# A change to a kernel

A Trainium2 kernel in raw Bass. Each change is traced through the code before it is run; then its result is given, and at the end why.

## The inputs

From the reference program:

~~~python
kernel_name = 'mk_adaln_d1_jaxref_r8_660649'
_drawn_inputs = setup_inputs
def setup_inputs(seed: int=0):
    np.random.seed(seed)
    _w = jnp.asarray
    def _L0_attn_setup():
        import jax, jax.numpy as jnp
        import numpy as np
        B, L, C = (4, 128, 128)
        H = 8
        D = C // H
        MAX_SAMPLES = 32
        HALF_S = MAX_SAMPLES // 2
        S = 2 * HALF_S + 1
        K = 64
        MAX_FREQ = 16.0
        MIN_FREQ = 1.0
        def _silu(v):
            return v * jax.nn.sigmoid(v)
        key = jax.random.key(seed)
        ks = jax.random.split(key, 6)
        x = jax.random.normal(ks[0], (B, L, C), dtype=jnp.float32)
        wave_w = jax.random.normal(ks[1], (2 * H, C), dtype=jnp.float32) * 0.02
        wave_b = jnp.zeros((2 * H,), dtype=jnp.float32)
        kernel_w = jax.random.normal(ks[2], (H * K, C), dtype=jnp.float32) * (0.1 / np.sqrt(C))
        kernel_b = jnp.zeros((H * K,), dtype=jnp.float32)
        out_w = jax.random.normal(ks[3], (C, C), dtype=jnp.float32) * (0.1 / np.sqrt(C))
        return {'x': x, 'wave_w': wave_w, 'wave_b': wave_b, 'kernel_w': kernel_w, 'kernel_b': kernel_b, 'out_w': out_w}
    _L0_attn_in = _L0_attn_setup()
    def _L0_ffn_setup():
        import jax, jax.numpy as jnp
        import numpy as np
        TOP_K = 2
        key = jax.random.key(seed)
        ks = jax.random.split(key, 5)
        B, S, H, E = (2, 128, 128, 8)
        return {'hidden_states': jax.random.normal(ks[0], (B, S, H), dtype=jnp.float32), 'router_w': jax.random.normal(ks[1], (E, H), dtype=jnp.float32) * 0.02, 'router_b': jax.random.normal(ks[2], (E,), dtype=jnp.float32) * 0.02, 'expert_w': jax.random.normal(ks[3], (E, H, H), dtype=jnp.float32) * 0.02, 'expert_b': jax.random.normal(ks[4], (E, H), dtype=jnp.float32) * 0.02}
    _L0_ffn_in = _L0_ffn_setup()
    _L0_c = _w((lambda *s: np.random.randn(*s).astype(np.float32) * 0.05)(16, 128))
    _L0_wmod = _w((lambda *s: np.random.randn(*s).astype(np.float32) * 0.05)(128, 6 * 128) * 128 ** (-0.5))
    _d = {'L0_attn_x': _L0_attn_in['x'], 'L0_attn_wave_w': _L0_attn_in['wave_w'], 'L0_attn_wave_b': _L0_attn_in['wave_b'], 'L0_attn_kernel_w': _L0_attn_in['kernel_w'], 'L0_attn_kernel_b': _L0_attn_in['kernel_b'], 'L0_attn_out_w': _L0_attn_in['out_w'], 'L0_ffn_router_w': _L0_ffn_in['router_w'], 'L0_ffn_router_b': _L0_ffn_in['router_b'], 'L0_ffn_expert_w': _L0_ffn_in['expert_w'], 'L0_ffn_expert_b': _L0_ffn_in['expert_b'], 'L0_c': _L0_c, 'L0_wmod': _L0_wmod}
    _x0 = _d['L0_attn_x']
    _d['L0_attn_x'] = jax.random.normal(jax.random.fold_in(jax.random.key(seed), 1), (16, 256, 128), dtype=_x0.dtype)
    del _x0
    return _d
def setup_inputs(seed=0):
    import zlib
    import numpy as np
    out = dict(_drawn_inputs(seed))
    spreads = {'L0_attn_wave_b': (0.0, 0.8), 'L0_attn_kernel_b': (0.0, 0.8)}
    factors = {'L0_attn_wave_w': 8.0,
     'L0_attn_kernel_w': 8.0,
     'L0_attn_out_w': 8.0,
     'L0_ffn_router_b': 2.758,
     'L0_ffn_expert_b': 8.0}
    for name, (base, spread) in spreads.items():
        noise = np.random.default_rng([zlib.crc32(name.encode()), seed]).standard_normal(out[name].shape)
        drawn = base * np.exp(spread * noise) if base else spread * noise
        out[name] = jnp.asarray(drawn.astype(out[name].dtype))
    for name, factor in factors.items():
        out[name] = (out[name] * factor).astype(out[name].dtype)
    return out
~~~

## The kernel

This version passes the check below. Parts that the changes do not touch are left out, as marked.

~~~python
from contextlib import ExitStack
import numpy as np
import concourse.bass as bass
from concourse import mybir
ALU = mybir.AluOpType
ACT = mybir.ActivationFunctionType
AX = mybir.AxisListType
F32 = mybir.dt.float32
BF16 = mybir.dt.bfloat16
I16 = mybir.dt.int16
P = 128
B, L, C = 16, 256, 128
LT = L // P
H, D = 8, 16
S, HALF = 33, 16
E = 8
EM = E - 1
EPS = 1e-5
NP = 3
NW = H * S
HG = 3
NG = -(-H // HG)
UNITS = ((0, 1),) + tuple((i, 2) for i in range(1, B - 1, 2)) + ((B - 1, 1),)
NU = len(UNITS)
BT = 2 * LT
BLK = 6
NB = -(-L // BLK)
SHIFT = 28
STAGES = ((5, 0, 9), (4, 12, 45), (3, 4, 50), (2, 0, 46), (1, 0, 44), (0, 0, 43))
NGRID = 50
WIDE = 64
ROWS = H + 1
RW = ROWS * S
MW = NB * BLK
OVER = MW - L
AW = MW + OVER
END, FAR = 19, 10
FREQ_MID, FREQ_T = 8.5, 7.5
PHASE = 16.0
ROUND = 12582912.0
def constants():
# ... lines 42 to 51 left out
    c["ends"] = np.broadcast_to(np.tile(ends, BT).reshape(1, -1), (P, BT * 2 * END)).astype(np.float32)
    p = np.arange(P, dtype=np.float32)
    c["lcol"] = np.stack([P + p if bt % LT else L - 1 - p for bt in range(BT)], axis=1)
    c["erow"] = np.broadcast_to(np.tile(np.arange(E, dtype=np.float32), NP), (P, NP * E)).copy()
    c["pmask"] = (np.arange(NP * E)[:, None] // E == np.arange(NP)[None, :]).astype(np.float32)
# ... lines 57 to 59 left out
PACKS = {
# ... lines 61 to 68 left out
def build(nc, t):
    ctx = ExitStack()
    with ctx:
        def sb(name, shape, dt=F32):
            return ctx.enter_context(nc.sbuf_tensor(name, shape, dt))
        def bank(name):
            return ctx.enter_context(nc.psum_tensor(name, [P, 512], F32))
        def sem(name):
            return ctx.enter_context(nc.semaphore(name))
        packs, at = {}, {}
        for pack, (rows, columns) in PACKS.items():
            if pack in ("proj", "bias"):
                continue
            packs[pack] = sb(pack, [rows, sum(n for _, n in columns)])
            c0 = 0
            for name, n in columns:
                at[name] = packs[pack][:, c0:c0 + n]
                c0 += n
        ident, xrow, off, lcol, erow = (at[n] for n in ("ident", "xrow", "off", "lcol", "erow"))
        ends = at["ends"].rearrange("p (a s) -> p a s", s=2 * END)
# ... lines 89 to 98 left out
        ebt = sb("ebt", [NP * E, 2, C], BF16); ebp = sb("ebp", [NP * E, C], BF16)
        sel = sb("sel", [NP * E, EM, P], BF16)
        warm = sb("warm", [P, 512], BF16)
        cT = sb("cT", [P, B]); scT = sb("scT", [P, B])
# ... lines 103 to 113 left out
        T = [sb(f"T{i}", [P, BT, ROWS, WIDE]) for i in range(2)]
# ... lines 115 to 118 left out
        mask = sb("mask", [P, len(STAGES), BT, NGRID], I16)
        lpe = sb("lpe", [P, BT, 2])
        fe = sb("fe", [P, BT, 2 * END]); kap = sb("kap", [P, BT, 2, END])
        prodN = sb("prodN", [P, BT, H, END]); prodF = sb("prodF", [P, BT, H, FAR]); endw = sb("endw", [P, BT, 2, H])
        c = sb("c", [P, BT, MW])
        AT = sb("AT", [P, BT, H, AW])
        A = [sb(f"A{i}", [P, LT, H, L]) for i in range(2)]
        aoT = sb("aoT", [P, BT * P])
        y = sb("y", [P, BT * P])
        st2 = sb("st2", [P, BT, 6]); mv2 = sb("mv2", [P, BT, 2])
        sum2 = sb("sum2", [P, BT]); sq2 = sb("sq2", [P, BT]); ve2 = sb("ve2", [P, BT]); rs2 = sb("rs2", [P, BT])
        mu2 = sb("mu2", [P, BT]); nm2 = sb("nm2", [P, BT])
        xn2 = sb("xn2", [P, BT, C])
        h2T = sb("h2T", [P, BT * P]); h2L = sb("h2L", [P, L])
        lg = sb("lg", [P, BT, E]); top = sb("top", [P, BT, E]); topi = sb("topi", [P, BT, E], mybir.dt.uint32)
        hit = sb("hit", [P, BT, 2, NP * E], BF16); ident16 = sb("ident16", [P, P], BF16);
        mkT = sb("mkT", [NP * E, BT * P], BF16); mkL = sb("mkL", [NP * E, L], BF16)
        mkb = [sb(f"mkb{i}", [P, EM, BT * P], BF16) for i in range(2)]
        hm = [sb(f"hm{i}", [P, EM, L]) for i in range(2)]
        moeT = sb("moeT", [P, BT * P])
        scratch = nc.dram_tensor("mask_rows", (2, EM, BT * P), BF16, kind="Internal").ap()
        pT = [bank("pT0"), bank("pT1")]
        pR = [bank("pR0"), bank("pR1")]
        pX = bank("pX")
        pY = bank("pY")
        pE = bank("pE")
        pL = bank("pL")
        d_c = sem("d_c"); d_wmod = [sem(f"d_wmod{i}") for i in range(2)]; d_first = sem("d_first"); d_early = sem("d_early"); d_late = sem("d_late"); d_kb = sem("d_kb")
        d_proj = sem("d_proj"); d_bits = sem("d_bits"); d_exp = sem("d_exp")
        d_x = [sem(f"d_x{i}") for i in range(NU)]
        d_mk = sem("d_mk"); d_mkb = [sem(f"d_mkb{i}") for i in range(2)]
        d_out = sem("d_out")
        g_zero = sem("g_zero"); a_zero = sem("a_zero"); a_id = sem("a_id"); v_zero = sem("v_zero")
        v_kbp = sem("v_kbp"); v_ebp = sem("v_ebp"); v_modT = sem("v_modT"); v_gate = sem("v_gate")
        a_silc = sem("a_silc"); t_mod = sem("t_mod")
        v_bs1 = sem("v_bs1"); v_mv1 = sem("v_mv1"); v_ve1 = sem("v_ve1")
        a_sum1 = sem("a_sum1"); a_mu1 = sem("a_mu1"); a_sq1 = sem("a_sq1"); g_ve1 = sem("g_ve1"); g_rs1 = sem("g_rs1"); a_xn1 = sem("a_xn1")
        v_bs2 = sem("v_bs2"); v_mv2 = sem("v_mv2"); v_ve2 = sem("v_ve2")
        a_mu2 = sem("a_mu2"); a_sq2 = sem("a_sq2"); g_ve2 = sem("g_ve2"); g_rs2 = sem("g_rs2"); a_xn2 = sem("a_xn2")
        v_we = sem("v_we"); g_nm1 = sem("g_nm1"); g_nm2 = sem("g_nm2")
        t_xT = sem("t_xT"); a_hT = sem("a_hT"); t_hb = sem("t_hb"); a_hs = sem("a_hs")
        t_row = sem("t_row"); a_row = sem("a_row"); a_th = sem("a_th")
        v_sum = sem("v_sum"); v_f = sem("v_f"); v_fp = sem("v_fp"); v_inv = sem("v_inv"); v_lin = sem("v_lin"); a_u = sem("a_u"); a_uR = sem("a_uR")
        v_eI = sem("v_eI"); v_sc = sem("v_sc"); v_sf = sem("v_sf"); v_near = sem("v_near")
        v_mask = sem("v_mask"); v_lpe = sem("v_lpe"); v_fe = sem("v_fe"); v_pe = sem("v_pe"); v_kap = sem("v_kap")
        a_abs = sem("a_abs"); a_c = sem("a_c"); v_prod = sem("v_prod")
        v_net = sem("v_net"); v_mult = sem("v_mult"); v_end = sem("v_end"); v_endw = sem("v_endw")
        t_A = sem("t_A"); a_A = sem("a_A"); t_ao = sem("t_ao"); a_ao = sem("a_ao"); t_y = sem("t_y"); a_y = sem("a_y")
        a_g = sem("a_g"); t_g = sem("t_g"); v_x2 = sem("v_x2")
        t_x2T = sem("t_x2T"); a_h2T = sem("a_h2T"); t_lg = sem("t_lg"); v_lg = sem("v_lg")
        v_top = sem("v_top"); v_topi = sem("v_topi"); v_hit = sem("v_hit");
        t_mk = sem("t_mk"); a_mk = sem("a_mk"); t_mb = sem("t_mb"); v_hm = sem("v_hm")
        t_moe = sem("t_moe"); a_moe = sem("a_moe"); t_out = sem("t_out"); v_out = sem("v_out")
        block = ctx.enter_context(nc.Block())
        N_ZERO = 5
        LAST = NU - 1
        LATE = NU - 2
        EARLY = 2
        def spread(ap, shape, axis):
            return ap.unsqueeze(axis).to_broadcast(shape)
        def run(i, lag, stage, *args):
            if 0 <= i + lag < NU:
                stage(i + lag, *args)
        def second(i, lag, stage, *args):
            if 0 <= i + lag < NU and UNITS[i + lag][1] == 2:
                stage(i + lag, *args)
        def before(n):
            return UNITS[n][0] if n < NU else B
        def tiles(n):
            return LT * UNITS[n][1]
        def of_x(n):
            return x[:, LT * before(n):LT * before(n) + tiles(n), :]
        def rows_of(name, n):
            i0, ni = UNITS[n]
            return t[name][i0:i0 + ni].rearrange("b (t p) c -> p (b t) c", p=P)
        def moe_bank(n):
            return pY if n == LATE else pE
        def h2T_of(n):
            return h2L if n == LAST else h2T
        def mkT_of(n):
            return mkL if n == LAST else mkT
        def four_banks(k):
            return (pT[0], pT[1], pR[0], pR[1])[k % 4]
        def late_image(n, b):
            return before(n) + b - before(LATE)
        def masked_before(img):
            return img + 3 * max(img - before(LATE), 0)
        def scale_of(k, n, b):
            return modT[:, k, before(n) + b:before(n) + b + 1]
# ... lines 208 to 211 left out
        def cells_of(bt):
            return AT[:, bt, :, MW - 1::-1] if bt % LT == 0 else AT[:, bt, :, OVER:AW]
        @block.sync
        def _(sp):
            def load_x(n):
                sp.dma_start(of_x(n), rows_of("x", n)).then_inc(d_x[n], 16)
            load_x(0)
            sp.dma_start(packs["first"][:, :], t["first"]).then_inc(d_first, 16)
            sp.dma_start(proj[:, 0:NW + H], t["proj"][:, 0:NW + H]).then_inc(d_proj, 16)
            sp.dma_start(proj[:, NW + H:NW + 2 * H], t["proj"][:, NW + 32:NW + 40]).then_inc(d_proj, 16)
            load_x(1)
            sp.dma_start(packs["early"][:, :], t["early"]).then_inc(d_early, 16)
            sp.dma_start(bits[:, :, :], t["bits"].rearrange("p (k j) -> p k j", j=NGRID)).then_inc(d_bits, 16)
            sp.dma_start(packs["experts"][:, :], t["experts"]).then_inc(d_exp, 16)
            sp.wait_ge(a_hT, 1)
            load_x(2)
            sp.dma_start(packs["late"][:, :], t["late"]).then_inc(d_late, 16)
            sp.dma_start(rb[:, :], t["rb"].rearrange("(a e) -> a e", a=1).to_broadcast([P, E])).then_inc(d_late, 16)
            for n in range(3, NU):
                load_x(n)
            def masks(n):
                if n >= LATE:
                    return
                w = tiles(n) * P
                sp.wait_ge(a_mk, n + 1)
                if n >= 2:
                    sp.wait_ge(d_mkb[n % 2], 16 * (n // 2))
                sp.dma_start(scratch[n % 2][:, 0:w], mkT[0:EM, 0:w]).then_inc(d_mk, 16)
                sp.wait_ge(d_mk, 16 * (n + 1))
                if n >= 2:
                    sp.wait_ge(v_hm, before(n - 1))
                sp.dma_start(mkb[n % 2][:, :, 0:w], spread(scratch[n % 2][:, 0:w], [P, EM, w], 0)).then_inc(d_mkb[n % 2], 16)
            def store(n):
                sp.wait_ge(v_out, n + 1)
                sp.dma_start(rows_of("out", n), of_x(n)).then_inc(d_out, 16)
            for i in range(-2, NU + 2):
                run(i, -1, masks)
                run(i, -2, store)
            sp.wait_ge(d_out, 16 * NU)
        @block.gpsimd
        def _(pool):
            nc.gpsimd.memset(mhalf[:, :], -0.5).then_inc(g_zero, 1)
            nc.gpsimd.memset(proj[:, NW + 2 * H:RW], 0.0).then_inc(g_zero, 1)
            nc.gpsimd.memset(kbl[:, NW + 2 * H:RW], 0.0).then_inc(g_zero, 1)
            for i in range(2):
                nc.gpsimd.memset(hs[i][:, :, :, :], 0.0).then_inc(g_zero, 1)
            pool.wait_ge(g_zero, 1)
            def variance(w, sq, ve, done, count):
                nc.gpsimd.tensor_scalar(ve[:, 0:w], sq[:, 0:w], 1.0 / C, EPS, ALU.mult, ALU.add).then_inc(done, 1)
                pool.wait_ge(done, count)
            def rstd(n, ve, rs, out, mu, nm, last):
                w = tiles(n)
                nc.gpsimd.tensor_tensor(rs[:, 0:w], ve[:, 0:w], mhalf[:, 0:w], ALU.pow).then_inc(out, 1)
                pool.wait_ge(out, n + 1)
                nc.gpsimd.tensor_tensor(nm[:, 0:w], mu[:, 0:w], rs[:, 0:w], ALU.mult).then_inc(last, 1)
            def rstd1(n):
                if n > 0:
                    pool.wait_ge(a_xn1, n)
                if n < EARLY:
                    pool.wait_ge(v_ve1, n + 1)
                else:
                    pool.wait_ge(a_sq1, n - EARLY + 1)
                    variance(tiles(n), sq1, ve1, g_ve1, n - EARLY + 1)
                rstd(n, ve1, rs1, g_rs1, mu1, nm1, g_nm1)
            def rstd2(n):
                if n > 0:
                    pool.wait_ge(a_xn2, n)
                if n < LATE:
                    pool.wait_ge(a_sq2, n + 1)
                    variance(tiles(n), sq2, ve2, g_ve2, n + 1)
                else:
                    pool.wait_ge(v_ve2, n - LATE + 1)
                rstd(n, ve2, rs2, g_rs2, mu2, nm2, g_nm2)
            for i in range(-2, NU + 2):
                run(i, -1, rstd2)
                run(i, 2, rstd1)
        @block.scalar
        def _(act):
# ... lines 290 to 295 left out
            act.dma_start(wmod[:, 2 * C:6 * C], t["wmod"][:, 2 * C:6 * C]).then_inc(d_wmod[1], 16)
            def squares(n, junk, total, mu, meant, count, sq, done):
                w = tiles(n)
                nc.scalar.activation(mu[:, 0:w], total[:, 0:w], ACT.Copy, scale=-1.0 / C).then_inc(meant, 1)
                act.wait_ge(meant, count)
                for bt in range(w):
# ... lines 302 to 318 left out
            def stats2(n):
                act.wait_ge(v_x2, n + 1)
                if n > 0:
                    act.wait_ge(t_x2T, n)
                    act.wait_ge(g_nm2, n)
                squares(n, xn2, sum2, mu2, a_mu2, n + 1, sq2, a_sq2)
            def clear(bt):
                nc.scalar.activation(T[1][:, bt, :, :], spread(warm[:, 0:WIDE], [P, ROWS, WIDE], 1), ACT.Copy).then_inc(a_zero, 1)
            def normal(n, ready, xn, rs, nm, done):
                act.wait_ge(ready, n + 1)
# ... lines 329 to 337 left out
            def norm2(n):
                if n >= LATE:
                    act.wait_ge(t_x2T, n)
                normal(n, g_nm2, xn2, rs2, nm2, a_xn2)
# ... lines 342 to 372 left out
            def front_wave(n):
# ... lines 374 to 376 left out
                for q in range(LT):
                    own = slice(q, tiles(n), LT)
                    c0, c1 = (SHIFT, SHIFT + H) if q else (SHIFT + S - H, SHIFT + S - 2 * H)
                    nc.scalar.activation(th[:, own, 0, :], T[n % 2][:, own, H, c0:c0 + H], ACT.Tanh, scale=0.5)
                    ins = nc.scalar.activation(th[:, own, 1, :], T[n % 2][:, own, H, c1:c1 + H], ACT.Tanh,
                                               scale=1.0 if q else -1.0)
                ins.then_inc(a_th, 1)
            def front_u(n):
# ... lines 385 to 404 left out
            def front_fall(n):
                w = tiles(n)
                act.wait_ge(a_abs, BLK * (n + 1))
                nc.scalar.activation(c[:, 0:w, :], c[:, 0:w, :], ACT.Relu, bias=1.0, scale=-1.0).then_inc(a_c, 1)
            def mid_A(n, b, halves=(0, 1)):
                img = before(n) + b
                if n > 0:
                    act.wait_ge(t_ao, before(n - 1) + min(b, UNITS[n - 1][1] - 1) + 1)
                for m in halves:
                    for j in range(H // 2):
                        k = 4 * m + j
                        act.wait_ge(t_A, 8 * img + k + 1)
                        nc.scalar.activation(A[b][:, m, 2 * j:2 * j + 2, :].rearrange("p h l -> p (h l)"), four_banks(k)[:, :],
                                             ACT.Copy).then_inc(a_A, 1)
            def mid_ao(n):
                w = tiles(n) * P
                act.wait_ge(t_ao, before(n + 1))
                if n > 0:
                    act.wait_ge(t_y, n)
                nc.scalar.activation(aoT[:, 0:w], pY[:, 0:w], ACT.Copy).then_inc(a_ao, 1)
            def mid_y(n):
                w = tiles(n) * P
                act.wait_ge(t_y, n + 1)
                if n > 0:
                    act.wait_ge(t_g, n)
                nc.scalar.activation(y[:, 0:w], pY[:, 0:w], ACT.Silu).then_inc(a_y, 1)
            def mid_gate(n):
                if n == 0:
                    act.wait_ge(v_gate, 3)
                act.wait_ge(a_y, n + 1)
                for b in range(UNITS[n][1]):
                    nc.scalar.activation(y[:, b * L:(b + 1) * L], y[:, b * L:(b + 1) * L], ACT.Copy,
                                         scale=scale_of(2, n, b)).then_inc(a_g, 1)
            def back_h2T(n):
                act.wait_ge(t_x2T, n + 1)
                if n == 0:
                    act.wait_ge(v_modT, 4)
                if n > 0 and n != LAST:
                    act.wait_ge(v_hm, before(n))
                    act.wait_ge(t_lg, n)
                for b in range(UNITS[n][1]):
                    nc.scalar.activation(h2T_of(n)[:, b * L:(b + 1) * L], pX[:, b * L:(b + 1) * L], ACT.Identity,
                                         bias=scale_of(3, n, b), scale=scale_of(4, n, b)).then_inc(a_h2T, 1)
            def back_mk(n):
                w = tiles(n) * P
                act.wait_ge(t_mk, n + 1)
                if 0 < n < LAST:
                    act.wait_ge(t_moe, before(n))
                    act.wait_ge(d_mk, 16 * n)
                nc.scalar.activation(mkT_of(n)[:, 0:w], pL[0:NP * E, 0:w], ACT.Copy).then_inc(a_mk, 1)
            def back_moe(n):
                if n > 0:
                    act.wait_ge(t_out, n)
                act.wait_ge(t_moe, before(n + 1))
                for b in range(UNITS[n][1]):
                    nc.scalar.activation(moeT[:, b * L:(b + 1) * L], moe_bank(n)[:, b * L:(b + 1) * L], ACT.Copy,
                                         scale=scale_of(5, n, b)).then_inc(a_moe, 1)
            for i in range(-2, LAST):
                second(i, -1, mid_A, 1)
                run(i, 1, front_hT)
                if i == -1:
                    clear(1)
                    clear(2)
                run(i, 0, front_c, 0, 1)
                run(i, -1, mid_ao)
                run(i, 0, front_c, 1, 2)
                run(i, 1, front_row, 0)
                run(i, 0, front_c, 2, 3)
                run(i, -1, mid_y)
                run(i, -1, mid_gate)
                run(i, 1, front_row, 1)
                run(i, 0, front_c, 3, BLK)
                run(i, 1, front_row, 2)
                run(i, 1, front_row, 3)
                run(i, 1, front_wave)
                if i == -1:
                    clear(3)
                    act.wait_ge(d_first, 16)
                    nc.scalar.activation(ident16[:, :], ident, ACT.Copy).then_inc(a_id, 1)
                run(i, -1, stats2)
                run(i, 0, front_fall)
                if i >= 0:
                    run(i, 1, front_hs)
                run(i, -1, norm2)
                run(i, 2, sums1)
                run(i, -1, back_h2T)
                run(i, 1, front_u)
                if i < 0:
                    run(i, 1, front_hs)
                run(i, 2, squares1)
                run(i, -2, back_moe)
                run(i, 0, mid_A, 0)
                run(i, -1, back_mk)
                run(i, 2, norm1)
                if i == -2:
                    act.wait_ge(v_zero, 1)
                    clear(0)
            mid_A(LATE, 1)
            front_c(LAST, 0, BLK)
            mid_ao(LATE)
            front_fall(LAST)
            mid_y(LATE)
            mid_gate(LATE)
            mid_A(LAST, 0)
            norm2(LATE)
            mid_ao(LAST)
            back_h2T(LATE)
            mid_y(LAST)
            mid_gate(LAST)
            back_mk(LATE)
            back_moe(LATE - 1)
            norm2(LAST)
            back_h2T(LAST)
            back_mk(LAST)
            back_moe(LATE)
            back_moe(LAST)
        @block.vector
        def _(dve):
            def parts_of(x_, rest, parts, done):
                nc.vector.tensor_copy(parts[:, 0, :], x_).then_inc(done, 1)
                dve.wait_ge(done, 1)
                nc.vector.tensor_tensor(rest, x_, parts[:, 0, :], ALU.subtract).then_inc(done, 1)
                dve.wait_ge(done, 2)
                nc.vector.tensor_copy(parts[:, 1, :], rest).then_inc(done, 1)
                dve.wait_ge(done, 3)
                nc.vector.tensor_tensor(parts[:, 2, :], rest, parts[:, 1, :], ALU.subtract).then_inc(done, 1)
            def on_partitions(parts, sums_, out, of_part, done):
                dve.wait_ge(done, 4)
                nc.vector.tensor_scalar(sums_[:, 0, :], parts[:, 0, :], of_part[:, 0:1], None, ALU.mult).then_inc(done, 1)
                dve.wait_ge(done, 5)
                nc.vector.scalar_tensor_tensor(sums_[:, 1, :], parts[:, 1, :], of_part[:, 1:2], sums_[:, 0, :],
                                               ALU.mult, ALU.add).then_inc(done, 1)
                dve.wait_ge(done, 6)
                nc.vector.scalar_tensor_tensor(out, parts[:, 2, :], of_part[:, 2:3], sums_[:, 1, :],
                                               ALU.mult, ALU.add).then_inc(done, 1)
            def start():
                nc.vector.memset(warm[:, :], 0.0).then_inc(v_zero, 1)
                nc.vector.memset(one[:, :], 1.0).then_inc(v_zero, 1)
                nc.vector.memset(T[0][:, :, :, :], 0.0).then_inc(v_zero, 1)
            def projection_parts():
                dve.wait_ge(d_kb, 32)
                dve.wait_ge(g_zero, 3)
                parts_of(kbl[:, :], kbr[:, :], kbs, v_kbp)
            def projection_rows():
                dve.wait_ge(d_first, 16)
                on_partitions(kbs, kbt, kbp[:, :], ident[0:NP, 0:NP], v_kbp)
# ... lines 551 to 554 left out
            def selectors():
                nc.vector.tensor_copy(sel[:, :, :], spread(ident[0:NP * E, 0:EM], [NP * E, EM, P], 2)).then_inc(v_ebp, 1)
            def expert_weights():
                dve.wait_ge(d_late, 32)
                nc.vector.tensor_tensor(weT[:, 0:EM, :], weT[:, 0:EM, :], spread(weT[:, EM, :], [P, EM, C], 1),
                                        ALU.subtract).then_inc(v_we, 1)
                dve.wait_ge(v_we, 1)
                nc.vector.tensor_scalar(weT[:, EM, :], weT[:, EM, :], 2.0, None, ALU.mult).then_inc(v_we, 1)
            def modulation(part):
                ks = slice(0, 2) if part == 0 else slice(2, 6)
                dve.wait_ge(t_mod, part + 1)
                nc.vector.tensor_copy(modT[:, ks, :].rearrange("p k b -> p (k b)"),
# ... lines 567 to 593 left out
            def stats2(n):
                w = tiles(n)
                dve.wait_ge(v_x2, n + 1)
                for bt in range(w):
                    ins = nc.vector.bn_stats(st2[:, bt, :], of_x(n)[:, bt, :])
                ins.then_inc(v_bs2, 1)
                dve.wait_ge(v_bs2, n - LATE + 1)
                for bt in range(w):
                    ins = nc.vector.bn_aggr(mv2[:, bt, :], st2[:, bt, :])
                ins.then_inc(v_mv2, 1)
                dve.wait_ge(v_mv2, n - LATE + 1)
                dve.wait_ge(g_nm2, n)
                nc.vector.tensor_scalar(mu2[:, 0:w], mv2[:, 0:w, 0], -1.0, None, ALU.mult)
                nc.vector.tensor_scalar(ve2[:, 0:w], mv2[:, 0:w, 1], EPS, None, ALU.add).then_inc(v_ve2, 1)
            def line(n):
# ... lines 609 to 623 left out
                nc.vector.scalar_tensor_tensor(nlf[:, 0:w], lp[:, 0:w], -1.0, invf[:, 0:w], ALU.mult, ALU.mult).then_inc(v_lin, 1)
                nc.vector.tensor_tensor(fe[:, 0:w, :], spread(f[:, 0:w], [P, w, 2 * END], 2), ends[:, 0:w, :],
                                        ALU.mult).then_inc(v_fe, 1)
            def both(n):
                return fe[:, 0:tiles(n), :].rearrange("p a (e s) -> p a e s", e=2)
            def past_ends(n):
# ... lines 630 to 632 left out
                nc.vector.tensor_tensor(both(n), both(n),
                                        spread(lpe[:, 0:w, :], [P, w, 2, END], 3), ALU.add).then_inc(v_pe, 1)
            def ends_of(n):
                dve.wait_ge(v_pe, n + 1)
                nc.vector.tensor_scalar(kap[:, 0:tiles(n), :, :], both(n), 0.0, 1.0, ALU.max, ALU.min).then_inc(v_kap, 1)
# ... lines 638 to 645 left out
            def stage_masks(n):
# ... lines 647 to 650 left out
                dve.wait_ge(v_eI, n + 1)
                nc.vector.tensor_tensor(mask[:, :, 0:w, :], spread(eI[:, 0:w, :], [P, nk, w, NGRID], 1),
                                        spread(bits[:, :, :], [P, nk, w, NGRID], 2), ALU.bitwise_and).then_inc(v_mask, 1)
            def offset(n):
                w = tiles(n)
# ... lines 656 to 658 left out
            def cells_from(n):
                w = tiles(n)
                dve.wait_ge(v_sf, n + 1)
                if n > 0:
                    dve.wait_ge(a_abs, BLK * n)
                nc.vector.tensor_tensor(near[:, 0:w, :], sf[:, 0:w, :], spread(f[:, 0:w], [P, w, NB], 2),
                                        ALU.mult).then_inc(v_near, 1)
            def network(n, stages):
                for k in stages:
                    bit, j0, j1 = STAGES[k]
                    if k == 0:
                        dve.wait_ge(v_mask, n + 1)
                        dve.wait_ge(v_prod, 2 * (n + 1))
                    else:
                        dve.wait_ge(v_net, len(STAGES) * n + k)
                    w = tiles(n)
                    rows = T[n % 2][:, 0:w, 0:H, :]
                    nc.vector.copy_predicated(rows[:, :, :, j0:j1],
                                              spread(mask[:, k, 0:w, j0:j1], [P, w, H, j1 - j0], 2),
                                              rows[:, :, :, j0 + (1 << bit):j1 + (1 << bit)]).then_inc(v_net, 1)
            def product(n, far):
# ... lines 680 to 682 left out
                w = tiles(n)
                prod, side, c0, count = ((prodN, 1, SHIFT + S - END, END), (prodF, 0, SHIFT, FAR))[far]
                nc.vector.tensor_tensor(prod[:, 0:w, :, :], T[n % 2][:, 0:w, 0:H, c0:c0 + count],
                                        spread(kap[:, 0:w, side, 0:count], [P, w, H, count], 2), ALU.mult).then_inc(v_prod, 1)
            def sum_ends(n, far):
                w = tiles(n)
                dve.wait_ge(v_prod, 2 * (n + 1))
                if n > 0:
                    dve.wait_ge(v_end, before(n))
                cells = endw[:, 0:w, :, :].rearrange("p (b t) e h -> p b (t e) h", t=LT)
                own, prod = ((slice(0, 4, 3), prodN), (slice(1, 3), prodF))[far]
                src = prod[:, 0:w, :, :].rearrange("p (b t) h s -> p b t h s", t=LT)
                nc.vector.tensor_reduce(cells[:, :, own, :], src, AX.X, ALU.add).then_inc(v_endw, 1)
            def spread_out(n, bt):
                b = bt // LT
                if bt == 0:
                    dve.wait_ge(v_net, len(STAGES) * (n + 1))
                    dve.wait_ge(a_c, n + 1)
                if n > 0 and bt % LT == 0:
                    dve.wait_ge(t_A, 8 * (before(n - 1) + min(b, UNITS[n - 1][1] - 1) + 1))
                nc.vector.tensor_tensor(
                    cells_of(bt).rearrange("p h (j r) -> p h j r", r=BLK),
                    spread(T[n % 2][:, bt, 0:H, 0:NB], [P, H, NB, BLK], 3),
                    spread(c[:, bt, :].rearrange("p (j r) -> p j r", r=BLK), [P, H, NB, BLK], 1),
                    ALU.mult).then_inc(v_mult, 1)
            def set_ends(n, b):
                dve.wait_ge(v_mult, LT * (before(n) + b + 1))
                dve.wait_ge(v_endw, 2 * (n + 1))
                nc.vector.tensor_copy(AT[:, 2 * b:2 * b + 2, :, OVER:AW:L - 1],
                                      endw[:, 2 * b:2 * b + 2, :, :].rearrange("p t e h -> p t h e")).then_inc(v_end, 1)
            def residual(n):
                dve.wait_ge(t_g, n + 1)
                if n > 0:
                    dve.wait_ge(a_mu2, min(n, LATE))
                for bt in range(tiles(n)):
                    ins = nc.vector.scalar_tensor_tensor(of_x(n)[:, bt, :], pY[:, bt * C:(bt + 1) * C], 1.0, of_x(n)[:, bt, :],
                                                         ALU.mult, ALU.add, accum_out=sum2[:, bt:bt + 1])
                ins.then_inc(v_x2, 1)
            def route(n):
                logits(n)
                best(n)
                hits(n)
            def logits(n):
                w = tiles(n)
                if n == 0:
                    dve.wait_ge(d_late, 32)
                dve.wait_ge(t_lg, n + 1)
                nc.vector.tensor_tensor(lg[:, 0:w, :], pL[:, 0:w * E].rearrange("p (a e) -> p a e", e=E),
                                        spread(rb[:, :], [P, w, E], 1), ALU.add).then_inc(v_lg, 1)
            def best(n):
                dve.wait_ge(v_lg, n + 1)
                for bt in range(tiles(n)):
                    nc.vector.max(top[:, bt, :], lg[:, bt, :]).then_inc(v_top, 1)
                for bt in range(tiles(n)):
                    dve.wait_ge(v_top, LT * before(n) + bt + 1)
                    nc.vector.max_index(topi[:, bt, :], top[:, bt, :], lg[:, bt, :]).then_inc(v_topi, 1)
            def hits(n):
                w = tiles(n)
                dve.wait_ge(v_topi, LT * before(n + 1))
                if n > 0:
                    dve.wait_ge(t_mk, n)
                nc.vector.tensor_tensor(hit[:, 0:w, :, :], spread(spread(erow, [P, 2, NP * E], 1), [P, w, 2, NP * E], 1),
                                        spread(topi[:, 0:w, 0:2], [P, w, 2, NP * E], 3), ALU.is_equal).then_inc(v_hit, 1)
            def masked(n, b, quarters=range(4)):
                dve.wait_ge(a_h2T, before(n) + b + 1)
                if n > 0:
                    dve.wait_ge(t_moe, before(n - 1) + min(b, UNITS[n - 1][1] - 1) + 1)
                own = h2T_of(n)[:, b * L:(b + 1) * L]
                if n >= LATE:
                    for k in quarters:
                        dve.wait_ge(t_mb, 4 * late_image(n, b) + k + 1)
                        ne = min(2, EM - 2 * k)
                        nc.vector.tensor_tensor(hm[b][:, 2 * k:2 * k + ne, :],
                                                four_banks(k)[:, 0:ne * L].rearrange("p (e l) -> p e l", e=ne),
                                                spread(own, [P, ne, L], 1), ALU.mult).then_inc(v_hm, 1)
                    return
                if b == 0:
                    dve.wait_ge(d_mkb[n % 2], 16 * (n // 2 + 1))
                nc.vector.tensor_tensor(hm[b][:, :, :], mkb[n % 2][:, :, b * L:(b + 1) * L],
                                        spread(own, [P, EM, L], 1), ALU.mult).then_inc(v_hm, 1)
            def total(n):
                dve.wait_ge(t_out, n + 1)
                nc.vector.tensor_tensor(of_x(n), moe_bank(n)[:, 0:tiles(n) * C].rearrange("p (a c) -> p a c", c=C),
                                        of_x(n),
                                        ALU.add).then_inc(v_out, 1)
            start()
            stats1(0)
            projection_parts()
            modulation(0)
            projection_rows()
            for i in range(-1, LAST):
                run(i, 0, network, range(0, 1))
                if i == -1:
                    stats1(1)
                    expert_parts()
                run(i, 0, sum_ends, 0)
                run(i, 0, network, range(1, 2))
                run(i, 0, sum_ends, 1)
                run(i, 0, network, range(2, 4))
                run(i, -2, masked, 0)
                run(i, 0, network, range(4, 5))
                run(i, -1, residual)
                second(i, -2, masked, 1)
                run(i, 0, network, range(5, 6))
                if i == 0:
                    selectors()
                elif i == 1:
                    expert_weights()
                run(i, 1, line)
                run(i, 1, past_ends)
                run(i, 1, ends_of)
                run(i, 1, product, 0)
                run(i, 1, product, 1)
                run(i, 0, spread_out, 0)
                run(i, 0, spread_out, 1)
                run(i, 1, places)
                run(i, 0, set_ends, 0)
                run(i, 1, moves)
                run(i, -1, logits)
                run(i, 1, stage_masks)
                run(i, -1, best)
                run(i, 1, offset)
                run(i, -1, hits)
                second(i, 0, spread_out, 2)
                second(i, 0, spread_out, 3)
                run(i, 1, cells_from)
                second(i, 0, set_ends, 1)
                run(i, -2, total)
                if i == 0:
                    modulation(1)
                    gates()
            network(LAST, range(0, 1))
            sum_ends(LAST, 0)
            network(LAST, range(1, 2))
            sum_ends(LAST, 1)
            network(LAST, range(2, 6))
            masked(LATE - 1, 0)
            spread_out(LAST, 0)
            spread_out(LAST, 1)
            set_ends(LAST, 0)
            residual(LATE)
            stats2(LATE)
            dve.wait_ge(g_rs2, LATE + 1)
            masked(LATE - 1, 1)
            route(LATE)
            residual(LAST)
            stats2(LAST)
            masked(LATE, 0)
            total(LATE - 1)
            masked(LATE, 1, range(0, 2))
            route(LAST)
            masked(LATE, 1, range(2, 4))
            masked(LAST, 0)
            total(LATE)
            total(LAST)
        @block.tensor
        def _(pe):
            mm = nc.tensor.matmul
            def warm_up(count, bank=pE):
                for _ in range(count):
                    mm(bank[:, :], warm[:, 0:P], warm[:, :], start=True, stop=True)
            pe.wait_ge(v_zero, 1)
            warm_up(9)
            pe.wait_ge(a_silc, 1)
            def modulation(part, ks):
                pe.wait_ge(d_wmod[part], 16)
                for k in ks:
                    ins = mm(pL[:, k * B:(k + 1) * B], wmod[:, k * C:(k + 1) * C], scT[:, :], start=True, stop=True)
                ins.then_inc(t_mod, 1)
            modulation(0, range(0, 2))
            warm_up(5)
            pe.wait_ge(d_first, 16)
            def front_xT(n):
                pe.wait_ge(a_xn1, n + 1)
                if n > 0:
                    pe.wait_ge(a_hs, n)
                if n > 2:
                    pe.wait_ge(a_h2T, before(n - 2))
                for bt in range(tiles(n)):
                    ins = nc.tensor.transpose(pX[:, bt * P:(bt + 1) * P], xn1[:, bt, :], ident)
                ins.then_inc(t_xT, 1)
# ... lines 864 to 881 left out
            def front_hb(n):
# ... lines 883 to 885 left out
                ins.then_inc(t_hb, 1)
            def mid_A(n, b, m):
                img = before(n) + b
                if m == 0:
                    pe.wait_ge(v_end, img + 1)
                for j in range(H // 2):
                    k = 4 * m + j
                    if 8 * img + k >= 4:
                        pe.wait_ge(a_A, 8 * img + k - 3)
                    if j == 2:
                        pe.wait_ge(a_row, LT * before(min(n + 2, NU)))
                    for a in range(2):
                        for i in range(LT):
                            c0 = (2 * a + i) * P
                            ins = nc.tensor.transpose(four_banks(k)[:, c0:c0 + P],
                                                      AT[:, 2 * b + i, 2 * j + a, OVER + m * P:OVER + (m + 1) * P], ident)
                    ins.then_inc(t_A, 1)
            def mid_attend(n, b, m):
                img = before(n) + b
                pe.wait_ge(a_A, 8 * img + 4 * m + 4)
                if b == 0 and m == 0:
                    pe.wait_ge(a_hs, n + 1)
                    if n > 0:
                        pe.wait_ge(v_x2, n)
                for a in range(2):
                    for j in range(H // 2):
                        hh = 2 * j + a
                        ins = mm(pY[32 * j:32 * j + 32, b * L:(b + 1) * L], hs[n % 2][:, 2 * b + m, hh, :], A[b][:, m, hh, :],
                                 start=(m == 0 and a == 0), stop=(m == LT - 1 and a == 1))
                if m == LT - 1:
                    ins.then_inc(t_ao, 1)
            def mid_y(n):
                w = tiles(n) * P
                if n == 0:
                    pe.wait_ge(d_late, 32)
                pe.wait_ge(a_ao, n + 1)
                mm(pY[:, 0:w], owT, aoT[:, 0:w], start=True, stop=True).then_inc(t_y, 1)
            def mid_gate(n):
                pe.wait_ge(a_g, before(n + 1))
                for bt in range(tiles(n)):
                    ins = nc.tensor.transpose(pY[:, bt * C:(bt + 1) * C], y[:, bt * P:(bt + 1) * P], ident)
                ins.then_inc(t_g, 1)
            def back_x2T(n):
                pe.wait_ge(a_xn2, n + 1)
                pe.wait_ge(a_hs, min(n + 3, NU))
                if n > 0:
                    pe.wait_ge(a_h2T, before(n))
                for bt in range(tiles(n)):
                    ins = nc.tensor.transpose(pX[:, bt * P:(bt + 1) * P], xn2[:, bt, :], ident)
                ins.then_inc(t_x2T, 1)
            def back_logits(n):
                if n == 0:
                    pe.wait_ge(d_late, 32)
                    pe.wait_ge(v_modT, 3)
                pe.wait_ge(a_h2T, before(n + 1))
                if n > 0:
                    pe.wait_ge(a_mk, n)
                for bt in range(tiles(n)):
                    ins = mm(pL[:, bt * E:(bt + 1) * E], h2T_of(n)[:, bt * P:(bt + 1) * P], rwT, start=True, stop=True)
                ins.then_inc(t_lg, 1)
            def back_mk(n):
                pe.wait_ge(v_hit, n + 1)
                if n == 0:
                    pe.wait_ge(a_id, 1)
                for bt in range(tiles(n)):
                    for k in range(2):
                        ins = mm(pL[0:NP * E, bt * P:(bt + 1) * P], hit[:, bt, k, :], ident16[:, :],
                                 start=(k == 0), stop=(k == 1))
                ins.then_inc(t_mk, 1)
            def back_mb(n, b):
                pe.wait_ge(a_mk, n + 1)
                q = late_image(n, b)
                for k in range(4):
                    if q > 0:
                        pe.wait_ge(v_hm, masked_before(before(n) + b - 1) + k + 1)
                    for a in range(min(2, EM - 2 * k)):
                        ins = mm(four_banks(k)[:, a * L:(a + 1) * L], sel[:, 2 * k + a, :], mkT_of(n)[:, b * L:(b + 1) * L],
                                 start=True, stop=True)
                    ins.then_inc(t_mb, 1)
            def back_experts(n, b, own=range(EM)):
                img = before(n) + b
                if own[0] == 0:
                    if b == 0:
                        back_plain(n)
                    if n < LATE:
                        pe.wait_ge(v_hm, img + 1)
                for e in own:
                    if n >= LATE and e % 2 == 0:
                        pe.wait_ge(v_hm, masked_before(img) + e // 2 + 1)
                    ins = mm(moe_bank(n)[:, b * L:(b + 1) * L], weT[:, e, :], hm[b][:, e, :], start=False,
                             stop=(e == EM - 1 and b == UNITS[n][1] - 1))
                if own[-1] == EM - 1:
                    ins.then_inc(t_moe, 1)
            def back_plain(n):
# ... lines 980 to 982 left out
                if n == LATE:
                    pe.wait_ge(v_x2, NU)
                elif n == LAST:
                    pe.wait_ge(v_out, LATE)
                elif n > 0:
                    pe.wait_ge(v_out, n)
                pe.wait_ge(a_mk, n + 1)
                w = tiles(n) * P
                mm(moe_bank(n)[:, 0:w], weT[:, EM, :], h2T_of(n)[:, 0:w], start=True, stop=False)
                mm(moe_bank(n)[:, 0:w], ebp[:, :], mkT_of(n)[:, 0:w], start=False, stop=False)
            def back_out(n):
                pe.wait_ge(a_moe, before(n + 1))
                for bt in range(tiles(n)):
                    ins = nc.tensor.transpose(moe_bank(n)[:, bt * P:(bt + 1) * P], moeT[:, bt * P:(bt + 1) * P], ident)
                ins.then_inc(t_out, 1)
            for i in range(-2, LAST):
                second(i, -1, mid_A, 1, 0)
                run(i, 1, front_xT)
                second(i, -1, mid_A, 1, 1)
                second(i, -1, mid_attend, 1, 0)
                second(i, -1, mid_attend, 1, 1)
                run(i, 1, front_row, 0)
                run(i, -1, mid_y)
                run(i, 1, front_row, 1)
                run(i, -1, mid_gate)
                run(i, 1, front_row, 2, 3)
                if i == -1:
                    modulation(1, range(2, 6))
                run(i, 1, front_hb)
                if i == -1:
                    warm_up(18)
                run(i, -2, back_experts, 0)
                second(i, -2, back_experts, 1, range(0, 2))
                if i == 1:
                    warm_up(18)
                elif i == 2:
                    warm_up(12, pT[0])
                run(i, -1, back_x2T)
                second(i, -2, back_experts, 1, range(2, EM))
                if 0 < i < 3:
                    warm_up(4, pT[0])
                run(i, -1, back_logits)
                if i == 0:
                    warm_up(38)
                elif i > 0:
                    warm_up(2, pT[0])
                run(i, 0, mid_A, 0, 0)
                run(i, -2, back_out)
                run(i, 0, mid_A, 0, 1)
                run(i, -1, back_mk)
                run(i, 0, mid_attend, 0, 0)
                run(i, 0, mid_attend, 0, 1)
            mid_A(LATE, 1, 0)
            mid_A(LATE, 1, 1)
            mid_attend(LATE, 1, 0)
            mid_attend(LATE, 1, 1)
            warm_up(5, pT[0])
            mid_y(LATE)
            warm_up(6, pT[0])
            back_experts(LATE - 1, 0, range(0, 2))
            mid_gate(LATE)
            back_experts(LATE - 1, 0, range(2, EM))
            mid_A(LAST, 0, 0)
            mid_A(LAST, 0, 1)
            mid_attend(LAST, 0, 0)
            mid_attend(LAST, 0, 1)
            back_experts(LATE - 1, 1, range(0, 1))
            back_x2T(LATE)
            mid_y(LAST)
            back_experts(LATE - 1, 1, range(1, 3))
            back_logits(LATE)
            mid_gate(LAST)
            back_experts(LATE - 1, 1, range(3, 6))
            back_mk(LATE)
            back_experts(LATE - 1, 1, range(6, EM))
            back_mb(LATE, 0)
            back_out(LATE - 1)
            back_experts(LATE, 0, range(0, 4))
            back_x2T(LAST)
            back_experts(LATE, 0, range(4, 6))
            back_logits(LAST)
            back_mb(LATE, 1)
            back_experts(LATE, 0, range(6, EM))
            back_experts(LATE, 1, range(0, 3))
            back_mk(LAST)
            back_experts(LATE, 1, range(3, 6))
            back_mb(LAST, 0)
            back_experts(LATE, 1, range(6, EM))
            back_experts(LAST, 0, range(0, 4))
            back_out(LATE)
            back_experts(LAST, 0, range(4, EM))
            back_out(LAST)
def kernel(L0_attn_x, L0_attn_wave_w, L0_attn_wave_b, L0_attn_kernel_w, L0_attn_kernel_b, L0_attn_out_w,
           L0_ffn_router_w, L0_ffn_router_b, L0_ffn_expert_w, L0_ffn_expert_b, L0_c, L0_wmod):
    import concourse.bacc as bacc
    from concourse.bass_utils import run_bass_kernel_spmd
    a = lambda x: np.ascontiguousarray(np.asarray(x))
    K = L0_attn_kernel_w.shape[0] // H
    arrays = constants()
    arrays["x"] = a(L0_attn_x)
    arrays["kwl"] = a(np.asarray(L0_attn_kernel_w).reshape(H, K, C)[:, :S].transpose(2, 0, 1)).reshape(C, NW)
    kb = np.zeros(NG * HG * S, np.float32)
    kb[:NW] = np.asarray(L0_attn_kernel_b).reshape(H, K)[:, :S].reshape(NW)
    arrays["kb"] = kb.reshape(NG, HG * S).T
    arrays["kbl"] = a(np.asarray(L0_attn_kernel_b).reshape(H, K)[:, :S].reshape(1, NW))
    arrays["wvT"], arrays["wvb"] = np.zeros((C, 40), np.float32), np.zeros((40, 1), np.float32)
    for r0, r1 in ((0, 0), (32, H)):
        arrays["wvT"][:, r0:r0 + H] = np.asarray(L0_attn_wave_w)[r1:r1 + H].T
# ... lines 1091 to 1095 left out
    arrays["eb"] = a(np.tile(np.asarray(L0_ffn_expert_b), (NP, 1)))
# ... lines 1097 to 1102 left out
    for name, v in arrays.items():
        v = a(v)
        feed[f"in_{name}"] = v
        t[name] = nc.dram_tensor(f"in_{name}", v.shape, mybir.dt.from_np(v.dtype), kind="ExternalInput").ap()
    t["mod"] = nc.dram_tensor("mod_rows", (B, 6, C), F32, kind="Internal").ap()
    t["weights"] = nc.dram_tensor("weights", (NW, L), F32, kind="Internal").ap()
    t["out"] = nc.dram_tensor("out_0", (B, L, C), F32, kind="ExternalOutput").ap()
# ... lines 1110 to 1113 left out
~~~

## The check

Each version is built for the chip and then run in the instruction-level simulator with its race detector on. The run must end, and the outputs must be finite and agree with the reference within bounds. A version can fail by a data race, a semaphore race, a deadlock, NaN or inf, wrong values, a read of memory that it has not written, or a refusal by the build. The simulator fills memory that was never written with NaN and refuses most reads of bytes that still belong to an earlier tile.

## Change 1, to the kernel above

~~~diff
--- before.py
+++ after.py
@@ -147,7 +147,7 @@
         d_proj = sem("d_proj"); d_bits = sem("d_bits"); d_exp = sem("d_exp")
         d_x = [sem(f"d_x{i}") for i in range(NU)]
         d_mk = sem("d_mk"); d_mkb = [sem(f"d_mkb{i}") for i in range(2)]
-        d_out = sem("d_out")
+        d_mkl = sem("d_mkl"); d_out = sem("d_out")
         g_zero = sem("g_zero"); a_zero = sem("a_zero"); a_id = sem("a_id"); v_zero = sem("v_zero")
         v_kbp = sem("v_kbp"); v_ebp = sem("v_ebp"); v_modT = sem("v_modT"); v_gate = sem("v_gate")
         a_silc = sem("a_silc"); t_mod = sem("t_mod")
@@ -240,7 +240,10 @@
                 sp.wait_ge(d_mk, 16 * (n + 1))
                 if n >= 2:
                     sp.wait_ge(v_hm, before(n - 1))
-                sp.dma_start(mkb[n % 2][:, :, 0:w], spread(scratch[n % 2][:, 0:w], [P, EM, w], 0)).then_inc(d_mkb[n % 2], 16)
+                parts = ((0, L, d_mkb[n % 2]), (L, w, d_mkl)) if n == LATE - 1 else ((0, w, d_mkb[n % 2]),)
+                for c0, c1, landed in parts:
+                    sp.dma_start(mkb[n % 2][:, :, c0:c1],
+                                 spread(scratch[n % 2][:, c0:c1], [P, EM, c1 - c0], 0)).then_inc(landed, 16)
             def store(n):
                 sp.wait_ge(v_out, n + 1)
                 sp.dma_start(rows_of("out", n), of_x(n)).then_inc(d_out, 16)
@@ -493,8 +496,12 @@
                     run(i, 1, front_hs)
                 run(i, 2, squares1)
                 run(i, -2, back_moe)
-                run(i, 0, mid_A, 0)
-                run(i, -1, back_mk)
+                run(i, 0, mid_A, 0, (0,))
+                if i == LATE:
+                    back_mk(LATE - 1)
+                run(i, 0, mid_A, 0, (1,))
+                if i < LATE:
+                    run(i, -1, back_mk)
                 run(i, 2, norm1)
                 if i == -2:
                     act.wait_ge(v_zero, 1)
@@ -505,6 +512,7 @@
             front_fall(LAST)
             mid_y(LATE)
             mid_gate(LATE)
+            back_moe(LATE - 1)
             mid_A(LAST, 0)
             norm2(LATE)
             mid_ao(LAST)
@@ -512,7 +520,6 @@
             mid_y(LAST)
             mid_gate(LAST)
             back_mk(LATE)
-            back_moe(LATE - 1)
             norm2(LAST)
             back_h2T(LAST)
             back_mk(LAST)
@@ -758,6 +765,8 @@
                     return
                 if b == 0:
                     dve.wait_ge(d_mkb[n % 2], 16 * (n // 2 + 1))
+                elif n == LATE - 1:
+                    dve.wait_ge(d_mkl, 16)
                 nc.vector.tensor_tensor(hm[b][:, :, :], mkb[n % 2][:, :, b * L:(b + 1) * L],
                                         spread(own, [P, EM, L], 1), ALU.mult).then_inc(v_hm, 1)
             def total(n):
@@ -815,20 +824,20 @@
             sum_ends(LAST, 0)
             network(LAST, range(1, 2))
             sum_ends(LAST, 1)
-            network(LAST, range(2, 6))
             masked(LATE - 1, 0)
+            network(LAST, range(2, 4))
+            masked(LATE - 1, 1)
+            network(LAST, range(4, 6))
             spread_out(LAST, 0)
             spread_out(LAST, 1)
             set_ends(LAST, 0)
             residual(LATE)
             stats2(LATE)
-            dve.wait_ge(g_rs2, LATE + 1)
-            masked(LATE - 1, 1)
             route(LATE)
             residual(LAST)
             stats2(LAST)
+            total(LATE - 1)
             masked(LATE, 0)
-            total(LATE - 1)
             masked(LATE, 1, range(0, 2))
             route(LAST)
             masked(LATE, 1, range(2, 4))
@@ -1028,35 +1037,35 @@
                     warm_up(2, pT[0])
                 run(i, 0, mid_A, 0, 0)
                 run(i, -2, back_out)
+                if i == LATE:
+                    back_mk(LATE - 1)
                 run(i, 0, mid_A, 0, 1)
-                run(i, -1, back_mk)
+                if i < LATE:
+                    run(i, -1, back_mk)
                 run(i, 0, mid_attend, 0, 0)
                 run(i, 0, mid_attend, 0, 1)
             mid_A(LATE, 1, 0)
             mid_A(LATE, 1, 1)
             mid_attend(LATE, 1, 0)
             mid_attend(LATE, 1, 1)
-            warm_up(5, pT[0])
+            back_experts(LATE - 1, 0, range(0, 4))
             mid_y(LATE)
-            warm_up(6, pT[0])
-            back_experts(LATE - 1, 0, range(0, 2))
+            back_experts(LATE - 1, 0, range(4, EM))
             mid_gate(LATE)
-            back_experts(LATE - 1, 0, range(2, EM))
+            back_experts(LATE - 1, 1)
+            warm_up(8, pT[0])
             mid_A(LAST, 0, 0)
             mid_A(LAST, 0, 1)
+            back_out(LATE - 1)
             mid_attend(LAST, 0, 0)
             mid_attend(LAST, 0, 1)
-            back_experts(LATE - 1, 1, range(0, 1))
             back_x2T(LATE)
             mid_y(LAST)
-            back_experts(LATE - 1, 1, range(1, 3))
             back_logits(LATE)
             mid_gate(LAST)
-            back_experts(LATE - 1, 1, range(3, 6))
+            warm_up(4, pT[0])
             back_mk(LATE)
-            back_experts(LATE - 1, 1, range(6, EM))
             back_mb(LATE, 0)
-            back_out(LATE - 1)
             back_experts(LATE, 0, range(0, 4))
             back_x2T(LAST)
             back_experts(LATE, 0, range(4, 6))
~~~

### Trace

1. The hunks in order.
 - New semaphore `d_mkl`.
 - SP `masks`: for `n == LATE - 1` the `mkb` load becomes two DMAs, columns 0:256 on `d_mkb[n % 2]` and 256:w on `d_mkl`.
 - ACT loop: `mid_A(i, 0)` is split into halves. At i == LATE, `back_mk(LATE-1)` goes between the halves.
 - ACT tail: `back_moe(LATE-1)` moves up to follow `mid_gate(LATE)`.
 - DVE `masked`: a wait on `d_mkl` for image 1 of unit LATE-1.
 - DVE tail: both `masked(LATE-1, ·)` move among the `network(LAST)` stages, the wait on `g_rs2` goes, and `total(LATE-1)` moves before `masked(LATE, 0)`.
 - PE loop: at i == LATE, `back_mk(LATE-1)` precedes `mid_A(LATE,0,1)`.
 - PE tail: `back_experts(LATE-1)` and `back_out(LATE-1)` move up, and the warm-ups into pT[0] change place and count.

2. Numbers. `UNITS` is (0,1), (1,2), (3,2) … (13,2), (15,1), so NU=9, LATE=7, LAST=8. before(5)=9, before(6)=11, before(7)=13, before(8)=15, before(9)=16. The main loops end at i=7.

3. Split mask load. Unit 6 has w=512, so the parts are 0:256 and 256:512. Both sides are [128, 7, 256]: `spread(scratch[0][:, c0:c1], ...)` and `mkb[0][:, :, c0:c1]`.
 - Does `d_mkb[0]` still reach its count? Units 0, 2, 4 and 6 each add 16, giving 64; `masked(6,0)` waits 16*(6//2+1)=64.
 - `d_mkl` gets one increment of 16 and one wait of 16. Two DMAs in flight sharing one semaphore could satisfy a wait early, as the Trainium skill's DMA page warns; here each part has its own.
 - Overwrite of `mkb[0]`: `sp.wait_ge(v_hm, before(n - 1))` is 9, which counts `masked(4,1)` (image 8). Both halves come after it.
 - Scratch rows: `sp.wait_ge(d_mk, 112)` precedes both reads. This hunk is sound.

4. Does the new `elif` catch other trips? `masked(n,1)` with n<6 skips it, n>=7 returns before it, and n=6 occurs only in the tail. For n<6 the `d_mkb` wait at b=0 covers the whole width.

5. ACT split for ordinary trips: at i=0..6, `(0,)` and `(1,)` run back to back with the same `t_ao` wait, which changes nothing. `if i < LATE: run(i, -1, back_mk)` covers units 0..5, and i=7 calls unit 6. None is lost or doubled, on ACT or PE.

6. Could the new order at i=7 form a cycle? PE runs `mid_A(7,0,0)`, `back_out(5)`, `back_mk(6)`, `mid_A(7,0,1)`.
 - `back_out(5)` needs a_moe 11. ACT's `back_moe(5)` stands before its `mid_A`.
 - `back_mk(6)` needs v_hit 7. DVE `hits(6)` stands after `set_ends(7,0)` and `logits(6)`, whose t_lg 7 comes from PE earlier in the same trip.
 - ACT `back_mk(6)` waits t_mk 7, t_moe 11 (PE `back_experts(5)`, same trip, earlier) and d_mk 96 (masks 0..5).
 - PE `mid_A(7,0,1)` at k=4 waits a_A >= 105, given by ACT's half 0, which precedes ACT's `back_mk(6)`.
 The waits of `places`, `moves`, `stage_masks` and `offset` are partly left out; no printed line links them to t_A of half 1. The printed lines contain no cycle.

7. pL at that point: `back_mk(6)` overwrites logits that DVE read. v_lg leads to v_top, v_topi and v_hit 7, so the read is over. Next writer `back_logits(7)` waits a_mk 7.

8. DVE tail start. `masked(6,0)` waits a_h2T 12, t_moe 9+0+1=10 and d_mkb 64. The last follows a_mk 7, already reachable by step 6. `masked(6,1)` waits a_h2T 13, t_moe 11 and d_mkl 16. PE `back_experts(5,·)` at i=7 gave t_moe 11, so hm[0] and hm[1] are free. v_hm rises to 12, then 13, in the order its waiters assume. `network(8, 2..)` still waits v_net 50 and up.

9. PE tail: `back_experts(6,0,range(0,4))`. `back_plain(6)` waits v_out 6 (DVE `total(5)` in the loop) and a_mk 7; three of its lines are left out. v_hm 12 comes from DVE before anything that needs `mid_y(7)`. The second slice starts with own[0]=4, so it has no wait; hm[0] is already ready. The last slice ends at e=6 and raises t_moe to 12. `back_experts(6,1)` has own[0]=0, waits v_hm 13, and raises t_moe to 13. The group in pE is opened once by `start=True` and no other write to pE falls between; `mid_y` and `mid_gate` use pY.

10. Warm-ups. `warm_up(8, pT[0])`: could ACT still be reading pT[0]? Its last reader is `mid_A(7,1)` k=4; `mid_attend(7,1,1)` waited a_A 8*14+8=120, which covers it. `warm_up(4, pT[0])` follows `mid_attend(8,0,1)`, which waited 128. Later writes there are on PE, and the Trainium skill's TensorE page says matmuls complete in program order.

11. `back_out(6)` between `mid_A(8,0,1)` and `mid_attend(8,0,0)` needs a_moe 13. ACT `back_moe(6)` waits t_out 6 and t_moe 13. PE gave 13 before `mid_A(8,0,0)`, and ACT needs nothing later. Then ACT serves `mid_A(8,0)`, which PE needs for a_A 121. DVE `set_ends(8,0)` needs a_c 9 from ACT `front_fall(8)`, placed before `back_moe(6)`. No circle. moeT: t_out 6 frees it. pE: the a_moe wait ends ACT's read before the transposes.

12. The removed `g_rs2` wait: what did it protect? `stats2(8)` rewrites mu2 and ve2, but it still has `dve.wait_ge(g_nm2, n)` = 8. Pool raises that after both the pow read of ve2 and the read of mu2. What of mv2, rewritten before that wait? DVE has passed `route(7)`, whose t_lg 8 follows a_h2T 15, a_xn2 8, g_nm2 8 and v_ve2 1. That chain orders the earlier mv2 read.

13. h2T and mkT reuse. `back_h2T(7)` waits v_hm 13, t_lg 7 and t_x2T 8. PE's `back_x2T(7)` follows `back_plain(6)`, so the h2T read there is done. `back_mk(7)` on ACT waits t_moe 13 and d_mk 112, so mkT's matmul and DMA readers are done.

14. DVE end. `route(7)` waits t_lg 8: PE reaches `back_logits(7)` through `mid_attend(8,0)` (v_x2 8, from `residual(7)`), `back_x2T(7)` and `mid_y(8)`, all earlier than any DVE step after `route(7)`. `residual(8)` waits t_g 9, given by PE `mid_gate(8)` before `back_mk(7)`. `total(6)` waits t_out 7, already given in step 11. `masked(7,0)` then waits t_mb 1..4 and t_moe 12. v_out 7 still precedes `back_plain(8)`, and `back_plain(7)` waits v_x2 9 before pY.

15. Weighing: no unordered pair, no cycle and no changed value appears in the printed lines. The riskiest new access is DVE's read of `mkb[0][:, :, 256:512]`, closed by `dve.wait_ge(d_mkl, 16)`. The next is the early `back_out(6)` into pE, closed by `pe.wait_ge(a_moe, before(n + 1))`. The remaining doubt lies in the left-out waits of step 6 and in `back_plain`. The forecast is that this version passes.

Verdict before the run: it passes the check (chance of passing: 90 in 100).

### Result

The version passed the check. It also gave the right result on a Trainium2 chip.

## Why change 1 passed

A near version failed with a semaphore race:

~~~text
SemaphoreRace: DVE (I-2179) waits for semaphore $120 d_mkb0 >= 64, which can be met by SP (I-117) (incremented it to 64) and also by SP (I-118) (incremented it to 80): on hardware the wait may pass after either.
~~~

From that version to this one:

~~~diff
--- before.py
+++ after.py
@@ -148,5 +148,5 @@
         d_x = [sem(f"d_x{i}") for i in range(NU)]
         d_mk = sem("d_mk"); d_mkb = [sem(f"d_mkb{i}") for i in range(2)]
-        d_out = sem("d_out")
+        d_mkl = sem("d_mkl"); d_out = sem("d_out")
         g_zero = sem("g_zero"); a_zero = sem("a_zero"); a_id = sem("a_id"); v_zero = sem("v_zero")
         v_kbp = sem("v_kbp"); v_ebp = sem("v_ebp"); v_modT = sem("v_modT"); v_gate = sem("v_gate")
@@ -241,7 +241,8 @@
                 if n >= 2:
                     sp.wait_ge(v_hm, before(n - 1))
-                for c0, c1 in ((0, L), (L, w)) if n == LATE - 1 else ((0, w),):
+                parts = ((0, L, d_mkb[n % 2]), (L, w, d_mkl)) if n == LATE - 1 else ((0, w, d_mkb[n % 2]),)
+                for c0, c1, landed in parts:
                     sp.dma_start(mkb[n % 2][:, :, c0:c1],
-                                 spread(scratch[n % 2][:, c0:c1], [P, EM, c1 - c0], 0)).then_inc(d_mkb[n % 2], 16)
+                                 spread(scratch[n % 2][:, c0:c1], [P, EM, c1 - c0], 0)).then_inc(landed, 16)
             def store(n):
                 sp.wait_ge(v_out, n + 1)
@@ -763,6 +764,8 @@
                                                 spread(own, [P, ne, L], 1), ALU.mult).then_inc(v_hm, 1)
                     return
-                if b == 0 or n == LATE - 1:
-                    dve.wait_ge(d_mkb[n % 2], 16 * (n // 2 + b + 1) if n == LATE - 1 else 16 * (n // 2 + 1))
+                if b == 0:
+                    dve.wait_ge(d_mkb[n % 2], 16 * (n // 2 + 1))
+                elif n == LATE - 1:
+                    dve.wait_ge(d_mkl, 16)
                 nc.vector.tensor_tensor(hm[b][:, :, :], mkb[n % 2][:, :, b * L:(b + 1) * L],
                                         spread(own, [P, EM, L], 1), ALU.mult).then_inc(v_hm, 1)
~~~

The change could most easily have broken where unit LATE-1 (unit 6) loads `mkb[0]` by two DMAs instead of one. Both are issued back to back by SP with no wait between them, and DVE consumes the halves separately: `masked(6,0)` reads columns 0:256, `masked(6,1)` columns 256:512.

What keeps it right is `parts = ((0, L, d_mkb[n % 2]), (L, w, d_mkl))`: each half has its own semaphore. Units 0, 2, 4 and 6 raise `d_mkb[0]` to 64, exactly what `masked(6,0)` waits for, and nothing raises it further. `d_mkl` has one increment of 16 and one wait, `dve.wait_ge(d_mkl, 16)`.

In the near version both halves incremented `d_mkb[n % 2]`. The message shows the result: the wait for `d_mkb0 >= 64` "can be met by SP (I-117) (incremented it to 64) and also by SP (I-118) (incremented it to 80)".

The deciding rule stands in the message, and the Trainium skill's DMA page gives the chip's reason: a DMA's engines finish independently, so a later DMA's early increments can fill the count of an earlier one still landing. `masked(6,0)` could then have read stale mask columns on a chip; likely, not run there.

The trace in hindsight. The forecast was right. Step 3 decided it: it counted 64 on `d_mkb[0]`, one 16 on `d_mkl`, and named the hazard of two DMAs in flight sharing a semaphore, which is the near version's failure. Step 15 ranked the read of columns 256:512 as riskiest and closed it by the right line, but the wait that the near version's message names, `d_mkb0 >= 64`, is the one before the other half, columns 0:256, in `masked(6,0)`.



Step 6 rested partly on the left-out waits of `places`, `moves`, `stage_masks` and `offset`, and step 9 on three unseen lines of `back_plain`; the pass settles, for the simulator, that no deadlock or race came from them, and the chip run gave the right result.

To carry over. When one DMA is split into pieces that are consumed separately while both are in flight, check that each piece has its own semaphore, and recount every threshold on the old one to see that each increment its wait did not count is ordered after that wait or after the increments the wait counted.
